# Causal mask of the self-attention scores: coarse part carried in spare rows of the stacked operands, diagonal part as 32-row matmuls

A Trainium2 kernel in raw Bass, reviewed for correctness before it was run.

## The reference

~~~python
import numpy as np
import jax
import jax.numpy as jnp
def _softmax(x, axis=-1):
    return jax.nn.softmax(x, axis=axis)
def _gelu(x):
    return jax.nn.gelu(x, approximate=True)
def _silu(x):
    return jax.nn.silu(x)
def _sigmoid(x):
    return jax.nn.sigmoid(x)
def _layernorm(x, axis=-1, eps=1e-05):
    m = jnp.mean(x, axis=axis, keepdims=True)
    v = jnp.var(x, axis=axis, keepdims=True)
    return (x - m) / jnp.sqrt(v + eps)
def _scatter_add(tgt, idx, src, axis=0):
    return tgt.at[idx].add(src)
def _segment_sum(src, seg, n):
    return jax.ops.segment_sum(src, seg, n)
kernel_name = 'mk_decoder_preln_d1_seqx_r8_3f6fa4'
def setup_inputs(seed: int=0):
    np.random.seed(seed)
    _w = jnp.asarray
    def _rec_inputs():
        import jax
        import jax.numpy as jnp
        _rk = jax.random.key(seed)
        x = 0.0002417 + 0.9998 * jax.random.normal(jax.random.fold_in(_rk, 1), (16, 256, 128), jnp.float32)
        _lenS = 256 - jax.random.randint(jax.random.fold_in(_rk, 7), (16,), 0, max(1, 256 // 4) + 1, jnp.int32)
        _lenS2 = 64 - jax.random.randint(jax.random.fold_in(_rk, 8), (16,), 0, max(1, 64 // 4) + 1, jnp.int32)
        _ctx_1024P = jax.random.normal(jax.random.fold_in(_rk, 11), (16, 16, 128), jnp.float32)
        _ctx_1024c = jax.random.dirichlet(jax.random.fold_in(_rk, 511), 0.3 * jnp.ones((16,), jnp.float32), (16, 64))
        _ctx_1024t = jnp.einsum('bsk,bkd->bsd', _ctx_1024c, _ctx_1024P)
        _ctx_1024t = _ctx_1024t * jax.lax.rsqrt(jnp.mean(jnp.square(_ctx_1024t)) + 1e-12) * 0.953939
        ctx_1024 = 7.22013e-05 + 1.00017 * (_ctx_1024t + 0.3 * jax.random.normal(jax.random.fold_in(_rk, 611), (16, 64, 128), jnp.float32))
        return (x, ctx_1024)
    x, ctx_1024 = _rec_inputs()
    def _L0_attn_setup():
        import jax, jax.numpy as jnp
        import numpy as np
        NUM_HEADS = 16
        LN_EPS = 1e-05
        key = jax.random.key(seed)
        ks = jax.random.split(key, 5)
        B, S, E = (4, 128, 128)
        x = jax.random.normal(ks[0], (B, S, E), dtype=jnp.float32)
        Wq = jax.random.normal(ks[1], (E, E), dtype=jnp.float32) * E ** (-0.5)
        Wk = jax.random.normal(ks[2], (E, E), dtype=jnp.float32) * E ** (-0.5)
        Wv = jax.random.normal(ks[3], (E, E), dtype=jnp.float32) * E ** (-0.5)
        Wo = jax.random.normal(ks[4], (E, E), dtype=jnp.float32) * E ** (-0.5)
        gamma = jnp.ones((E,), dtype=jnp.float32)
        beta = jnp.zeros((E,), dtype=jnp.float32)
        return {'x': x, 'Wq': Wq, 'Wk': Wk, 'Wv': Wv, 'Wo': Wo, 'gamma': gamma, 'beta': beta}
    _L0_attn_all = _L0_attn_setup()
    _L0_attn_in = {k: v for k, v in _L0_attn_all.items() if k in ('Wq', 'Wk', 'Wv', 'Wo', 'gamma', 'beta')}
    del _L0_attn_all
    def _L0_xattn_setup():
        import jax, jax.numpy as jnp
        import numpy as np
        D_MODEL = 128
        B, S = (4, 256)
        key = jax.random.key(seed)
        ks = jax.random.split(key, 10)
        s = 1.0 / np.sqrt(D_MODEL)
        return {'k': jax.random.normal(ks[0], (B, S, D_MODEL), jnp.float32), 'v': jax.random.normal(ks[1], (B, S, D_MODEL), jnp.float32), 'q': jax.random.normal(ks[2], (B, S, D_MODEL), jnp.float32), 'Wk': jax.random.normal(ks[3], (D_MODEL, D_MODEL), jnp.float32) * s, 'Wv': jax.random.normal(ks[4], (D_MODEL, D_MODEL), jnp.float32) * s, 'bv': jnp.zeros((D_MODEL,), jnp.float32), 'Wq': jax.random.normal(ks[5], (D_MODEL, D_MODEL), jnp.float32) * s, 'bq': jnp.zeros((D_MODEL,), jnp.float32), 'Wo': jax.random.normal(ks[6], (D_MODEL, D_MODEL), jnp.float32) * s, 'bo': jnp.zeros((D_MODEL,), jnp.float32)}
    _L0_xattn_all = _L0_xattn_setup()
    _L0_xattn_in = {k: v for k, v in _L0_xattn_all.items() if k in ('Wk', 'Wv', 'bv', 'Wq', 'bq', 'Wo', 'bo')}
    del _L0_xattn_all
    def _L0_ffn_setup():
        import jax, jax.numpy as jnp
        import numpy as np
        ALPHA = 1.5
        TEMP = 1.0
        N_ITER = 25
        THRESH = 1e-09
        def entmax_bisect(X, alpha=ALPHA, n_iter=N_ITER):
            d = X.shape[-1]
            inv_am1 = 1.0 / (alpha - 1.0)
            Xs = X * (alpha - 1.0)
            max_val = jnp.max(Xs, axis=-1, keepdims=True)
            tau_lo = max_val - 1.0
            tau_hi = max_val - (1.0 / d) ** (alpha - 1.0)
            f_lo = jnp.sum(jnp.maximum(Xs - tau_lo, 0.0) ** inv_am1, axis=-1, keepdims=True) - 1.0
            def body(i, carry):
                tau_lo, dm, _ = carry
                dm = dm * 0.5
                tau_m = tau_lo + dm
                f_m = jnp.sum(jnp.maximum(Xs - tau_m, 0.0) ** inv_am1, axis=-1, keepdims=True) - 1.0
                tau_lo = jnp.where(f_m * f_lo >= 0.0, tau_m, tau_lo)
                return (tau_lo, dm, tau_m)
            dm0 = tau_hi - tau_lo
            _, _, tau_m = jax.lax.fori_loop(0, n_iter, body, (tau_lo, dm0, tau_lo))
            p = jnp.maximum(Xs - tau_m, 0.0) ** inv_am1
            return p / jnp.sum(p, axis=-1, keepdims=True)
        key = jax.random.key(seed)
        ks = jax.random.split(key, 8)
        B, S, D, E = (2, 128, 128, 8)
        F = 4 * D
        return {'x': jax.random.normal(ks[0], (B, S, D), jnp.float32), 'Wr': jax.random.normal(ks[1], (D, E), jnp.float32) * 0.02, 'br': jnp.zeros((E,), jnp.float32), 'W1': jax.random.normal(ks[2], (E, D, F), jnp.float32) * 0.02, 'b1': jnp.zeros((E, F), jnp.float32), 'W2': jax.random.normal(ks[3], (E, F, D), jnp.float32) * 0.02, 'b2': jnp.zeros((E, D), jnp.float32)}
    _L0_ffn_all = _L0_ffn_setup()
    _L0_ffn_in = {k: v for k, v in _L0_ffn_all.items() if k in ('Wr', 'br', 'W1', 'b1', 'W2', 'b2')}
    del _L0_ffn_all
    return {'x': x, 'ctx_1024': ctx_1024, 'L0_attn_Wq': _L0_attn_in['Wq'], 'L0_attn_Wk': _L0_attn_in['Wk'], 'L0_attn_Wv': _L0_attn_in['Wv'], 'L0_attn_Wo': _L0_attn_in['Wo'], 'L0_attn_gamma': _L0_attn_in['gamma'], 'L0_attn_beta': _L0_attn_in['beta'], 'L0_xattn_Wk': _L0_xattn_in['Wk'], 'L0_xattn_Wv': _L0_xattn_in['Wv'], 'L0_xattn_bv': _L0_xattn_in['bv'], 'L0_xattn_Wq': _L0_xattn_in['Wq'], 'L0_xattn_bq': _L0_xattn_in['bq'], 'L0_xattn_Wo': _L0_xattn_in['Wo'], 'L0_xattn_bo': _L0_xattn_in['bo'], 'L0_ffn_Wr': _L0_ffn_in['Wr'], 'L0_ffn_br': _L0_ffn_in['br'], 'L0_ffn_W1': _L0_ffn_in['W1'], 'L0_ffn_b1': _L0_ffn_in['b1'], 'L0_ffn_W2': _L0_ffn_in['W2'], 'L0_ffn_b2': _L0_ffn_in['b2']}
def reference(x, ctx_1024, L0_attn_Wq, L0_attn_Wk, L0_attn_Wv, L0_attn_Wo, L0_attn_gamma, L0_attn_beta, L0_xattn_Wk, L0_xattn_Wv, L0_xattn_bv, L0_xattn_Wq, L0_xattn_bq, L0_xattn_Wo, L0_xattn_bo, L0_ffn_Wr, L0_ffn_br, L0_ffn_W1, L0_ffn_b1, L0_ffn_W2, L0_ffn_b2):
    import jax
    import jax.numpy as jnp
    def _L0_attn_ref(x, Wq, Wk, Wv, Wo, gamma, beta):
        import jax, jax.numpy as jnp
        import numpy as np
        NUM_HEADS = 16
        LN_EPS = 1e-05
        B, S, E = x.shape
        H = NUM_HEADS
        D = E // H
        scale = 1.0 / D ** 0.5
        q = x @ Wq.T
        k = x @ Wk.T * scale
        v = x @ Wv.T
        qh = q.reshape(B, S, H, D)
        kh = k.reshape(B, S, H, D)
        qk = jnp.einsum('bthd,bshd->bhts', qh, kh)
        causal = jnp.tril(jnp.ones((S, S), dtype=bool))
        qk = jnp.where(causal, qk, -jnp.inf)
        attn = jax.nn.softmax(qk, axis=-1)
        vh = v.reshape(B, S, D, H)
        qkv = jnp.einsum('bsdh,bhts->bthd', vh, attn)
        qkv = qkv.reshape(B, S, E)
        mu = jnp.mean(qkv, axis=-1, keepdims=True)
        var = jnp.mean(jnp.square(qkv - mu), axis=-1, keepdims=True)
        ln = (qkv - mu) * jax.lax.rsqrt(var + LN_EPS) * gamma + beta
        return ln @ Wo.T
    def _L0_xattn_ref(k, v, q, Wk, Wv, bv, Wq, bq, Wo, bo):
        import jax, jax.numpy as jnp
        import numpy as np
        D_MODEL = 128
        B, S = (4, 256)
        kp = jnp.einsum('bsd,ed->bse', k, Wk)
        vp = jnp.einsum('bsd,ed->bse', v, Wv) + bv
        qp = jnp.einsum('bsd,ed->bse', q, Wq) + bq
        scale = 1.0 / jnp.sqrt(jnp.float32(kp.shape[-1]))
        scores = jnp.einsum('bqd,bkd->bqk', qp, kp) * scale
        probs = jax.nn.softmax(scores, axis=-1)
        ctx = jnp.einsum('bqk,bkd->bqd', probs, vp)
        return jnp.einsum('bqd,ed->bqe', ctx, Wo) + bo
    def _L0_ffn_ref(x, Wr, br, W1, b1, W2, b2):
        import jax, jax.numpy as jnp
        import numpy as np
        ALPHA = 1.5
        TEMP = 1.0
        N_ITER = 25
        THRESH = 1e-09
        def entmax_bisect(X, alpha=ALPHA, n_iter=N_ITER):
            d = X.shape[-1]
            inv_am1 = 1.0 / (alpha - 1.0)
            Xs = X * (alpha - 1.0)
            max_val = jnp.max(Xs, axis=-1, keepdims=True)
            tau_lo = max_val - 1.0
            tau_hi = max_val - (1.0 / d) ** (alpha - 1.0)
            f_lo = jnp.sum(jnp.maximum(Xs - tau_lo, 0.0) ** inv_am1, axis=-1, keepdims=True) - 1.0
            def body(i, carry):
                tau_lo, dm, _ = carry
                dm = dm * 0.5
                tau_m = tau_lo + dm
                f_m = jnp.sum(jnp.maximum(Xs - tau_m, 0.0) ** inv_am1, axis=-1, keepdims=True) - 1.0
                tau_lo = jnp.where(f_m * f_lo >= 0.0, tau_m, tau_lo)
                return (tau_lo, dm, tau_m)
            dm0 = tau_hi - tau_lo
            _, _, tau_m = jax.lax.fori_loop(0, n_iter, body, (tau_lo, dm0, tau_lo))
            p = jnp.maximum(Xs - tau_m, 0.0) ** inv_am1
            return p / jnp.sum(p, axis=-1, keepdims=True)
        B, S, D = x.shape
        xt = x.reshape(B * S, D)
        logits = (xt @ Wr + br) / TEMP
        gates = entmax_bisect(logits)
        gates = jnp.where(gates > THRESH, gates, 0.0)
        h = jax.nn.relu(jnp.einsum('td,edf->etf', xt, W1) + b1[:, None, :])
        y = jnp.einsum('etf,efd->etd', h, W2) + b2[:, None, :]
        out = jnp.einsum('etd,te->td', y, gates)
        return out.reshape(B, S, D)
    x = x + _L0_attn_ref(_layernorm(x, axis=-1), L0_attn_Wq, L0_attn_Wk, L0_attn_Wv, L0_attn_Wo, L0_attn_gamma, L0_attn_beta)
    x = x + _L0_xattn_ref(ctx_1024, ctx_1024, _layernorm(x, axis=-1), L0_xattn_Wk, L0_xattn_Wv, L0_xattn_bv, L0_xattn_Wq, L0_xattn_bq, L0_xattn_Wo, L0_xattn_bo)
    x = x + _L0_ffn_ref(_layernorm(x, axis=-1), L0_ffn_Wr, L0_ffn_br, L0_ffn_W1, L0_ffn_b1, L0_ffn_W2, L0_ffn_b2)
    return x
_drawn_inputs = setup_inputs
def setup_inputs(seed=0):
    import zlib
    import numpy as np
    out = dict(_drawn_inputs(seed))
    spreads = {'L0_attn_gamma': (1.0, 0.2),
     'L0_attn_beta': (0.0, 0.1),
     'L0_xattn_bv': (0.0, 0.1),
     'L0_xattn_bq': (0.0, 0.445),
     'L0_xattn_bo': (0.0, 0.1),
     'L0_ffn_br': (0.0, 0.676),
     'L0_ffn_b1': (0.0, 0.8),
     'L0_ffn_b2': (0.0, 0.326)}
    factors = {'L0_ffn_Wr': 3.372, 'L0_ffn_W1': 3.408, 'L0_ffn_W2': 2.718}
    for name, (base, spread) in spreads.items():
        noise = np.random.default_rng([zlib.crc32(name.encode()), seed]).standard_normal(out[name].shape)
        drawn = base * np.exp(spread * noise) if base else spread * noise
        out[name] = jnp.asarray(drawn.astype(out[name].dtype))
    for name, factor in factors.items():
        out[name] = (out[name] * factor).astype(out[name].dtype)
    return out
~~~

## The kernel before

This version passed the check below.

Parts that the change does not touch are left out, as marked.

~~~python
import concourse.bass as bass
from concourse import mybir
from contextlib import ExitStack
from typing import NamedTuple
F32 = mybir.dt.float32
F32R = mybir.dt.float32r
BF16 = mybir.dt.bfloat16
ALU = mybir.AluOpType
ACT = mybir.ActivationFunctionType
AX = mybir.AxisListType
P = 128
B, S, E = 16, 256, 128
C = 64
H, D = 16, 8
NE, F = 8, 512
FB = F // P
TOK = 2 * S
NT = TOK // P
NP = B * S // TOK
NG, NJ = 4, 4
ROWS = 4 * D
VW = 32
LN_EPS = 1e-5
K_SCALE = float(D) ** -0.5
C_SCALE = float(E) ** -0.5
MASKED = -1e30
YB = 3
PG = 3
CHUNKS = NE * FB
HB = 3
EARLY = 4
LAG = 2
SLOTS = CHUNKS + LAG + 16
# ... lines 34 to 42 left out
Z_STEPS = [
# ... lines 44 to 69 left out
A_STEPS = [
# ... lines 71 to 105 left out
X_STEPS = [
# ... lines 107 to 122 left out
G_STEPS = [
    Step("YT", 0, "m", pe=13.51, dve=13.01, sp=0.5),
]
FIRST = [
# ... lines 127 to 129 left out
    Step("masks", 0, "-", pool=0.25),
    Step("xwv", 0, "t", pe=0.25, act=0.5, dve=1.75),
    Step("constants", 0, "-", pool=0.5),
    Step("Q", 0, "u", pe=0.5, act=0.75, dve=0.5),
    Step("K", 0, "y", pe=0.75, act=1, dve=0.75, sp=0.25),
    Step("xwk", 0, "v", pe=1, act=1.25, dve=1.5),
    Step("SZ", 1, "-", dve=1, pool=0.75),
    Step("V", 0, "s", pe=1.25, dve=1.25),
    Step("cT", 0, "m", pe=1.5, act=1.5, dve=2),
    Step("wr", 0, "y", pe=1.75, act=2, dve=3.5),
    Step("kp", 0, "u", pe=2, act=1.75, dve=3.75),
    Step("MAX", 0, "s", pe=2.25, dve=2.25),
    Step("w1r", 0, "-", act=2.25, pool=1),
    Step("MAX", 1, "t", pe=2.5, dve=2.5),
    Step("w1r", 1, "-", act=2.5, pool=1.25),
    Step("MAX", 2, "s", pe=2.75, dve=2.75),
    Step("w1r", 2, "-", act=2.75, pool=1.5),
    Step("MAX", 3, "t", pe=3, dve=3),
    Step("w1r", 3, "-", act=3, pool=1.75),
    Step("MAX", 4, "s", pe=3.25, dve=3.25),
    Step("pairs", 0, "-", act=3.5, dve=5.5),
    Step("MAX", 5, "t", pe=3.5, dve=4),
    Step("MAX", 6, "s", pe=3.75, dve=4.25),
    Step("MAX", 7, "t", pe=4, dve=4.5),
    Step("MAX", 8, "s", pe=4.25, dve=4.75),
# ... lines 155 to 262 left out
TABLES = ("wo", "gwo", "xwk", "xwv", "xwo", "bias", "wr", "cT", "kp", "vp", "ka", "vo", "w1")
BY_HI = ("xwk", "xwv", "xwo", "wr", "cT", "kp", "vp", "ka", "vo", "w1")
FILL = {("MAX", 0): 2, ("MAX", 1): 2, ("MAX", 2): 2, ("MAX", 5): 2, ("MAX", 6): 2, ("MAX", 9): 3, ("MAX", 13): 3, ("MAX", 14): 1, ("MAX", 16): 5, ("MAX", 19): 4, ("MAX", 22): 3, ("MAX", 23): 4, ("MT", 0): 1, ("MT", 1): 1, ("MT", 3): 4, ("PT", 1): 1, ("SC", 0): 1, ("SC", 2): 5, ("SC", 4): 3, ("SC", 5): 1, ("SC", 8): 1, ("SC", 11): 2, ("SC", 16): 2, ("SC", 17): 2, ("SC", 18): 2, ("SC", 19): 5, ("T1", 0): 2, ("T2", 0): 2, ("T2", 1): 2, ("T3", 0): 1, ("XO", 1): 1, ("bias", 0): 1, ("cT", 0): 5, ("gwo", 0): 5, ("kp", 0): 3, ("vp", 0): 2, ("w1", 0): 2, ("w1", 6): 2, ("w1", 7): 1, ("xwk", 0): 3, ("xwv", 0): 4}
PER = {"T1": 1, "Q": 1, "K": 1, "V": 1, "MAX": 12, "MT": 2, "SC": 16}
BUFFERS = "stmuvy"
NO_BUFFER = "-"
class Phase:
    KINDS = [("W", "A", "Z"), ("X", "A", "Z"), ("X", "A", "Z", "G"), ("X", "A", "G"), ("X", "G"), ("G",)]
    LOOP, ROUNDS = 2, NP - 3
    def __init__(self, kind, g=None, f=None, a=None, z=None):
        self.g, self.f, self.a, self.z = g, f, a, z
        self.parts = self.KINDS[kind]
# ... lines 275 to 293 left out
    def in_order(self, engine):
        place = Step._fields.index(engine)
        return sorted([s for s in self.all if s[place] is not None], key=lambda s: s[place])
    def fill(self, step):
        return self.before[step.buf] + self.order[step.buf].index(step[0:2])
    def find(self, name, n=0):
# ... lines 300 to 306 left out
    def chain(self, h):
        return "ab"[h]
    def steps(self, engine, slot, late=None):
        place = Step._fields.index(engine)
        return [s for s in self.in_order(engine)
# ... lines 312 to 320 left out
def bass_decoder_layer(nc, x, ctx_in, wq, wk, wv, wo, gamma, beta, xwk, xwv, xbv, xwq, xbq, xwo, xbo,
# ... lines 322 to 326 left out
    with ctx:
        def sb(name, shape, dt=F32):
            return ctx.enter_context(nc.sbuf_tensor(name, shape, dt))
        def ps(name, shape):
            return ctx.enter_context(nc.psum_tensor(name, shape, F32))
        def sem(name):
            return ctx.enter_context(nc.semaphore(name))
# ... lines 334 to 371 left out
        q_hi, q_lo, k_hi, k_lo = (qk[:, n, :] for n in range(4))
        stacks = sb("stacks", [P, 2, NG, TOK], F32R)
        qs, ks = stacks[:, 0], stacks[:, 1]
        v_t = sb("v_t", [P, NT, H, VW])
        negmax = sb("negmax", [P, NT, H])
        nm_hi, nm_lo = q_hi[0:H, :], q_lo[0:H, :]
        prob = sb("prob", [P, PG, NJ, 3 * P])
        attT = sb("attT", [P, 2, 2, S])
        rden = sb("rden", [P, NT, H])
# ... lines 381 to 393 left out
        w_in = sums[:, :, :, :].rearrange("p a k e -> p (a k) e")
        fT_hi = sb("fT_hi", [P, TOK], F32R)
        fT_lo = sb("fT_lo", [P, TOK], F32R)
        xT_hi, xT_lo = ({n: w[:, k * P:(k + 1) * P] for k, n in enumerate(("xwk", "xwv", "xwo"))}
                        for w in (fT_hi, fT_lo))
        h_hi = sb("h_hi", [P, HB, TOK], F32R)
        h_lo = sb("h_lo", [P, HB, TOK], F32R)
        with nc.sbuf_tensor("uT", [P, 2, TOK], F32R) as uT:
            uT_hi, uT_lo = uT[:, 0, :], uT[:, 1, :]
        y_sb = sb("y_sb", [P, YB, TOK])
        br_row = x1[0:1, 2, E // 2:E // 2 + NE]
        acc = sb("acc", [P, TOK])
        gate_b = sb("gate_b", [P, NE, TOK])
        stage = gate_b
        c_in = prob[:, 0, :, :].rearrange("p j t -> p (j t)")[:, 0:NP * E].rearrange("p (n e) -> p n e", e=E)
        b1_pairs = w2_lo[:, CHUNKS - 8:CHUNKS, :].rearrange("p c e -> p (c e)")
        xbo_pair, centre_r, share_r, ones_r = (w2_hi[:, CHUNKS - 4 + k, :] for k in range(4))
        whole = prob[:, 1, :, :].rearrange("p j t -> p (j t)")[:, 0:2 * F + E]
        (cT_hi, kp_hi, vp_hi), (cT_lo, kp_lo, vp_lo) = ([w[:, k, :] for k in range(3)] for w in (h_hi, h_lo))
        xs = sb("xs", [P, NT, NE])
        lmax = sb("lmax", [P, NT])
        below = sb("below", [P, NT, NE])
        over = sb("over", [P, NT * NE, NE])
        excess = sb("excess", [P, NT, NE])
        moments = sb("moments", [P, 3, NT, NE])
# ... lines 419 to 429 left out
        gate = sb("gate", [P, NT, NE])
        sbuf_s = ps("sbuf_s", [P, NJ, TOK])
        sbuf_m = ps("sbuf_m", [P, TOK])
        h_ps = ps("h_ps", [P, 2, TOK])
        y_ps = ps("y_ps", [P, TOK])
        ps_of = {"s": sbuf_s[:, 0, :], "t": sbuf_s[:, 2, :], "m": sbuf_m[:, :],
                 "u": h_ps[:, 0, :], "v": h_ps[:, 1, :], "y": y_ps[:, :]}
        halves = {"s": sbuf_s[:, 0:2, :], "t": sbuf_s[:, 2:4, :]}
        x_loaded = sem("x_loaded")
        xr_loaded = sem("xr_loaded")
# ... lines 440 to 462 left out
        dve_step = sem("dve_step")
        pool_step = sem("pool_step")
        full = {b: sem(f"full_{b}") for b in BUFFERS}
        free = {b: sem(f"free_{b}") for b in BUFFERS}
        var_made = {k: sem(f"var_made_{k}") for k in "zab"}
        vareps_made = {k: sem(f"vareps_made_{k}") for k in "zab"}
        rstd_made = {k: sem(f"rstd_made_{k}") for k in "zab"}
        normed = {k: sem(f"normed_{k}") for k in "zab"}
        hi_made = {k: sem(f"hi_made_{k}") for k in "zab"}
        stacked = sem("stacked")
        nm_stacked = [sem(f"nm_stacked_{b}") for b in range(2)]
        nm_cleared = sem("nm_cleared")
        pool_turn = sem("pool_turn")
        sp_turn = sem("sp_turn")
        prob_made = sem("prob_made")
        cmax_made = {k: sem(f"cmax_made_{k}") for k in "ab"}
        h_full = sem("h_full")
        hhi_made = sem("hhi_made")
        hlo_made = sem("hlo_made")
        second_done = sem("second_done")
        excess_made = sem("excess_made")
        y_made = sem("y_made")
        summed = sem("summed")
        g_spread = [sem(f"g_spread_{k}") for k in range(NE // 2)]
        kept_made = sem("kept_made")
# ... lines 488 to 492 left out
        def filled(eng, ph, step):
            eng.wait_ge(full[step.buf], ph.fill(step) + 1)
        def drained(eng, ph, name, n=0):
            step = ph.find(name, n)
            eng.wait_ge(free[step.buf], ph.fill(step) + 1)
        def words(ap):
            return ap.bitcast(F32)
        def pair_of_heads(n):
            return prob[:, n % 16 // 2 % PG, 2 * (n % 2):2 * (n % 2) + 2, :]
        def blocks(ap, first):
            b = ap.rearrange("p (c t) -> p c t", t=P)
            return b[:, 0:3:2, :] if first else b[:, 1, :]
        def stack_order(ap, u):
            return ap.rearrange("p (j d u v) -> p u j v d", d=D, u=2, v=2)[:, u]
        def head_order(ap, u):
            return ap.rearrange("p (u j v d) -> p u j v d", j=NJ, v=2, d=D)[:, u]
        def as_w2(ap):
            return ap.rearrange("p n f -> p (n f)").rearrange("p (c d) -> p c d", d=E)
        SPLIT = {"T1": ("z", 0, 3), "Q": ("z", 1, 3), "K": ("z", 2, 3),
                 "TA": ("a", 0, 4), "T2": ("a", 1, 4), "PT": ("a", 2, 4), "T3": ("a", 3, 4)}
        SPLIT_BUF = {"T1": (tT_hi, tT_lo), "Q": (q_hi, q_lo), "K": (k_hi, k_lo), "TA": (tT_hi, tT_lo),
                     "T2": (tT_hi, tT_lo), "PT": (cpT_hi, cpT_lo), "T3": (fT_hi, fT_lo)}
        SPLIT_SCALE = {"K": K_SCALE}
        SPLIT_PLUS = ("TA", "T2", "T3")
        SPLIT_HALVES = ("TA", "T2", "PT", "T3")
        STACK_DMAS = 6
        Y_USER = [max(k for k in range(-NE, e) if (k % NE) % YB == e % YB) for e in range(NE)]
        SQUARE = {"wo": 3, "xwk": 4, "xwv": 5, "xwo": 6}
        def hi_wait(eng, ph, s):
            k, at, n = SPLIT[s.name]
            pair = ph.z_pair(s.name, s.n) if k == "z" else ph.a
            eng.wait_ge(hi_made[k if k == "z" else ph.chain(s.n)], pair * n + at + 1)
        def z_rows(ph, n):
            return (uT_hi, uT_lo) if ph.first and n else (tT_hi[:, :], tT_lo[:, :])
        def split_bufs(ph, s):
            return z_rows(ph, s.n) if s.name == "T1" else [v[:, :] for v in SPLIT_BUF[s.name]]
        def split_words(ph, s):
            if s.name not in SPLIT_HALVES:
                return slice(0, TOK)
            ks = ph.tiles(s.n)
            return slice(ks[0] * P, (ks[-1] + 1) * P)
        @block.sync
        def _(sp):
            def row(v):
                return v.rearrange("(a e) -> a e", a=1)
            sp.dma_start(x_t[:, :, :], x_v[:, 0:NT, :]).then_inc(x_loaded, 16)
            for n, w in enumerate([wq, wk, wv]):
                sp.dma_start(w_in[:, n, :], w).then_inc(wq_loaded, 16)
            for n, v in enumerate([gamma, beta, xbv, xbq]):
                sp.dma_start(vec_rows[n:n + 1, :], row(v)).then_inc(wq_loaded, 16)
            for n, w in enumerate([wo, xwk, xwv, xwo, xwq]):
                sp.dma_start(w_in[:, 3 + n, :], w).then_inc(w_loaded, 16)
            sp.dma_start(bias_rows[:, :], b2).then_inc(w_loaded, 16)
# ... lines 546 to 549 left out
            def stack_rows(ph, n):
                drained(sp, ph, "Q", n)
                for r, src in enumerate((q_hi, q_lo, q_hi)):
                    sp.dma_start(words(qs[r:P:4, :, :]), words(src)).then_inc(stacked, 16)
                sp.sem_inc(sp_turn, 1)
                drained(sp, ph, "K", n)
                for r, src in enumerate((k_hi, k_hi, k_lo)):
                    sp.dma_start(words(ks[r:P:4, :, :]), words(src)).then_inc(stacked, 16)
            def nm_rows(ph, n):
                drained(sp, ph, "MT", n)
                b = n % 2
                t = slice(b * S, (b + 1) * S)
                for r, src in enumerate((nm_hi, nm_lo)):
                    sp.dma_start(words(qs[3 + 4 * r:P:ROWS, :, t]), words(src[:, t])).then_inc(nm_stacked[b], 16)
            def spread_gates(ph):
                drained(sp, ph, "GT")
                sp.sem_inc(sp_turn, 1)
                if ph.g is not None:
                    sp.wait_ge(summed, ph.f * NE)
                for e in range(NE):
                    sp.dma_start(gate_b[:, e, :], gT[e:P:NE, :].unsqueeze(1).to_broadcast([P // NE, NE, TOK]))\
                      .then_inc(g_spread[e // 2], 16)
            def step(ph, s):
                name, n = s[0:2]
                if name == "K":
                    stack_rows(ph, n)
                if name == "MT":
                    nm_rows(ph, n)
                if (name, n) == ("SC", 15):
                    filled(sp, ph, s)
                    for r in range(2):
                        sp.dma_start(words(qs[3 + 4 * r:P:ROWS, :, :]).rearrange("p g (a b) -> p (g a) b", b=P),
                                     zeros[:, :, :].to_broadcast([NJ, NG * NT, P]))\
                          .then_inc(nm_cleared, 16)
                if name == "GT":
                    spread_gates(ph)
                if name == "YT":
                    drained(sp, ph, name, n)
                    sp.dma_start(out_v[:, bass.ts(ph.g, NT), :], kept).then_inc(stored, 16)
                if name == "XL":
                    sp.wait_ge(hi_made["z"], (ph.z + n) * 3 - 2)
                    sp.dma_start(x_t[:, :, :], x_v[:, bass.ts(ph.z + n, NT), :]).then_inc(x_loaded, 16)
                if name == "RL":
                    if ph.f is not None:
                        sp.wait_ge(var_made["a"], (ph.a * 3 - 1) * NT)
                    sp.dma_start(x_r[:, :, :], x_v[:, bass.ts(ph.a, NT), :]).then_inc(xr_loaded, 16)
                if name == "w1L":
                    sp.dma_start(stage[:, :, :], w1.rearrange("n d f -> d n f")).then_inc(w1_loaded, 16)
                    sp.dma_start(whole[:, 2 * F:2 * F + E], row(xbo).to_broadcast([P, E])).then_inc(b_loaded, 16)
                    sp.dma_start(whole[:, 0:2 * F], b1.rearrange("(a n) f -> a (n f)", n=2).unsqueeze(1)
                                 .to_broadcast([NE // 2, 32, 2 * F])).then_inc(b_loaded, 16)
                if name == "w2L":
                    sp.wait_ge(w1_lo_made, NE // 2)
# ... lines 603 to 611 left out
        def _(pool):
            pool.memset(ident[:, :], 0.0).then_inc(ident_made, 1)
            pool.wait_ge(ident_made, 1)
            pool.affine_select(out=ident[:, :], in_=ident[:, :], compare_op=ALU.not_equal, fill=1.0, base=0,
                               pattern=[[-1, P]], channel_multiplier=1).then_inc(ident_made, 1)
            pool.memset(eps_t[:, :], LN_EPS).then_inc(mask_base, 1)
            pool.memset(minus_half[:, :], -0.5).then_inc(mask_base, 1)
            pool.memset(half[:, :], 0.5).then_inc(mask_base, 1)
            pool.memset(minus_one[:, :], -1.0).then_inc(mask_base, 1)
            pool.wait_ge(mask_base, 4)
            pool.memset(causal[:, :, :], 0.0).then_inc(mask_base, 1)
            pool.tensor_copy(ident_bf[:, :], ident[:, :]).then_inc(filler_made, 1)
            pool.wait_ge(mask_base, 5)
            pool.affine_select(out=causal[:, :, :], in_=causal[:, :, :], compare_op=ALU.is_ge, fill=MASKED,
                               base=0, pattern=[[0, NG], [-1, P]], channel_multiplier=1).then_inc(filler_made, 1)
            steps_done = [0]
            def mark(ins):
# ... lines 629 to 632 left out
            def constants():
# ... lines 634 to 636 left out
                pool.wait_ge(mask_base, 7)
                pool.affine_select(out=centre, in_=centre, compare_op=ALU.not_equal, fill=1.0 - 1.0 / P,
                                   base=0, pattern=[[-1, P]], channel_multiplier=1).then_inc(base_made, 1)
                pool.wait_ge(base_made, 3)
                pool.tensor_copy(centre_r, centre).then_inc(base_made, 1)
                pool.tensor_copy(share_r, share).then_inc(base_made, 1)
                pool.tensor_copy(ones_r, ones).then_inc(base_made, 1)
            def masks():
                pool.memset(words(qs[:, :, :]), 0.0).then_inc(const_made, 1)
                pool.memset(words(ks[:, :, :]), 1.0).then_inc(const_made, 1)
                pool.memset(v_t[:, :, :, :], 0.0).then_inc(mask_base, 1)
                pool.wait_ge(mask_base, 6)
                pool.memset(v_t[:, :, :, D:D + 1], 1.0).then_inc(const_made, 1)
                pool.memset(cp[:, :, :], 0.0).then_inc(const_made, 1)
                pool.memset(zeros[:, :, :], 0.0).then_inc(const_made, 1)
            def mask(ph, s):
                drained(pool, ph, "SC", s.n)
                pool.sem_inc(pool_turn, 1)
                v = pair_of_heads(s.n)[:, :, 0:2 * P]
                pool.affine_select(out=v, in_=v, compare_op=ALU.is_ge, fill=0.0, base=0,
                                   pattern=[[0, 2], [0, 2], [1, P]], channel_multiplier=-1).then_inc(prob_made, 1)
            def inverse_deviation(k, at, ks, on):
                w = slice(ks[0], ks[-1] + 1)
                pool.wait_ge(var_made[on], at * NT + NT)
                pool.tensor_tensor(vareps[k][:, w], mv[k][:, w, 1], eps_t[:, w], ALU.add).then_inc(vareps_made[on], 1)
                pool.tensor_tensor(drop0[k][:, w], mv[k][:, w, 0], minus_one[:, w], ALU.mult).then_inc(vareps_made[on], 1)
                pool.wait_ge(vareps_made[on], at * 3 + 2)
                pool.tensor_tensor(rstd[k][:, w], vareps[k][:, w], minus_half[:, w], ALU.pow).then_inc(vareps_made[on], 1)
                pool.wait_ge(vareps_made[on], at * 3 + 3)
                pool.tensor_tensor(drop[k][:, w], drop0[k][:, w], rstd[k][:, w], ALU.mult).then_inc(rstd_made[on], 1)
            def sum_of_eight(out, src, rows):
                mark(pool.tensor_tensor(halves4[:, 0:rows, :], src[:, :, 0:4], src[:, :, 4:8], ALU.add))
                settle()
                mark(pool.tensor_tensor(halves2[:, 0:rows, :], halves4[:, 0:rows, 0:2], halves4[:, 0:rows, 2:4], ALU.add))
                settle()
                mark(pool.tensor_tensor(out, halves2[:, 0:rows, 0], halves2[:, 0:rows, 1], ALU.add))
                settle()
            count, first, second = power[:, 0, :], power[:, 1, :], power[:, 2, :]
            def threshold(ph, n):
                if n == 0:
                    pool.wait_ge(excess_made, ph.f + 1)
                    pool.sem_inc(pool_turn, 1)
                    mark(pool.tensor_scalar(moments[:, 0, :, :], excess[:, :, :], 1.0, None, ALU.is_lt))
                    settle()
                    mark(pool.tensor_tensor(moments[:, 1, :, :], moments[:, 0, :, :], below[:, :, :], ALU.mult))
# ... lines 682 to 686 left out
                if n == 1:
                    mark(pool.tensor_scalar(disc[:, 0, :], second, 1.0, None, ALU.subtract))
                    mark(pool.tensor_tensor(disc[:, 1, :], first, first, ALU.mult))
                    mark(pool.tensor_tensor(part[:, :, :], below[:, :, :],
                                            count.unsqueeze(2).to_broadcast([P, NT, NE]), ALU.mult))
                    settle()
                    mark(pool.tensor_tensor(disc[:, 2, :], disc[:, 0, :], count, ALU.mult))
                    settle()
                    mark(pool.tensor_tensor(disc[:, 0, :], disc[:, 1, :], disc[:, 2, :], ALU.subtract))
                    settle()
                    mark(pool.tensor_scalar(disc[:, 1, :], disc[:, 0, :], 0.0, None, ALU.max))
                    settle()
                    mark(pool.tensor_tensor(root[:, :], disc[:, 1, :], half[:, :], ALU.pow))
                    settle()
                    mark(pool.tensor_tensor(bound[:, :], first, root[:, :], ALU.subtract))
                    settle()
                if n == 2:
                    mark(pool.tensor_tensor(part2[:, :, :], part[:, :, :],
                                            bound[:, :].unsqueeze(2).to_broadcast([P, NT, NE]), ALU.subtract))
                    settle()
                    mark(pool.tensor_scalar(part[:, :, :], part2[:, :, :], 0.0, None, ALU.max))
                    settle()
                    mark(pool.tensor_tensor(part2[:, :, :], part[:, :, :], part[:, :, :], ALU.mult))
                    settle()
                    sum_of_eight(mass[:, :], part2[:, :, :], NT)
                    pool.sem_inc(gate_turn, 1)
            def weigh(ph, e):
                y = y_sb[:, e % YB, :]
                pool.wait_ge(y_made, ph.f * NE + e + 1)
                pool.wait_ge(g_spread[e // 2], ph.f * 32 + 32)
                if e == 0:
                    if ph.g is not None:
                        filled(pool, ph, ph.find("YT"))
                    pool.tensor_tensor(acc[:, :], y, gate_b[:, e, :], ALU.mult).then_inc(summed, 1)
                else:
                    mark(pool.tensor_tensor(y, y, gate_b[:, e, :], ALU.mult))
                    settle()
                    pool.wait_ge(summed, ph.f * NE + e)
                    pool.tensor_tensor(acc[:, :], acc[:, :], y, ALU.add).then_inc(summed, 1)
            def step(ph, s):
                name, n = s[0:2]
                if name == "SC":
                    mask(ph, s)
                if name == "SZ":
# ... lines 731 to 741 left out
                if name == "w1r":
                    c = slice(2 * n, 2 * n + 2)
                    pool.wait_ge(w1_hi_made, n + 1)
                    pool.tensor_tensor(w1_lo[:, c, :], stage[:, c, :], w1_hi[:, c, :], ALU.subtract).then_inc(w1_lo_made, 1)
                if name == "w2":
                    c = slice(8 * n, 8 * n + 8)
                    pool.wait_ge(w2_hi_made, n + 1)
                    pool.tensor_tensor(w2_lo[:, c, :], as_w2(stage[:, :, :])[:, c, :], w2_hi[:, c, :],
                                       ALU.subtract).then_inc(w2_lo_made, 1)
                if name == "masks":
                    masks()
                if name == "constants":
                    constants()
            def body(ph):
                for t in range(SLOTS):
                    for s in ph.steps("pool", t):
                        step(ph, s)
                settle()
                pool.sem_inc(pool_turn, 1)
                pool.sem_clear(pool_step)
                steps_done[0] = 0
            run_phases(pool, body)
        @block.tensor
        def _(pe):
            def three(out_ap, w_hi, w_lo, m_hi, m_lo, start=True, stop=True):
                pe.matmul(out_ap, w_hi, m_lo, start=start, stop=False)
                pe.matmul(out_ap, w_lo, m_hi, start=False, stop=False)
                return pe.matmul(out_ap, w_hi, m_hi, start=False, stop=stop)
            pe.wait_ge(ident_made, 2)
            pe.wait_ge(wq_loaded, 16 * 7)
            for n in range(3):
                pe.transpose(sbuf_s[:, n, 0:P], w_in[:, n, :], ident[:, :])
            pe.transpose(sbuf_s[:, 3, 0:4], vec_rows[:, :], ident[0:4, 0:4]).then_inc(set_full, 1)
            pe.wait_ge(filler_made, 2)
            pe.wait_ge(set_free, 1)
            def transposes(dst, src, ks=range(NT)):
                for k in ks:
                    last = pe.transpose(dst[:, k * P:(k + 1) * P], src[:, k, :], ident[:, :])
                return last
            def centred(dst, w, bias_row, at):
                pe.matmul(dst, centre, w, start=True, stop=False)
                return pe.matmul(dst, share[at:at + 1, :], bias_row, start=False, stop=True)
            def project_rows(dst, t_hi, t_lo, w_hi, w_lo, ks=range(NT)):
                for k in ks:
                    w = slice(k * P, (k + 1) * P)
                    last = three(dst[:, w], t_hi[:, w], t_lo[:, w], w_hi, w_lo)
                return last
            def keep_clock(dst):
                pe.matmul(dst, ident_bf[:, :], causal[:, :, :], start=True, stop=True)
            def heads_of(ph, n):
                return range(NJ) if ph.f is not None else range(2 * (n % 2), 2 * (n % 2) + 2)
            def max_scores(ph, m):
                pair, n = ph.z_pair("MAX", m), m % 12
                b, kind = divmod(n // 2, 3)
                tile = 2 * b + (kind > 0)
                js = heads_of(ph, n)
                if n == 0:
                    pe.wait_ge(stacked, (pair + 1) * 16 * STACK_DMAS)
                    if ph.first and pair == 0:
                        pe.wait_ge(const_made, 5)
                    else:
                        pe.wait_ge(nm_cleared, pair * 32)
                gs, width = (range(NG), P) if kind == 0 else (range(2 * kind - 2, 2 * kind), S)
                for at, g in enumerate(gs):
                    for j in js:
                        r = slice(ROWS * j, ROWS * (j + 1))
                        pe.matmul(sbuf_s[:, j, at * width:(at + 1) * width],
                                  qs[r, g, tile * P:(tile + 1) * P], ks[r, g, b * S:b * S + width],
                                  start=(at == 0), stop=True, skip_group_check=(at > 0))
                for j in js:
                    diagonal = sbuf_s[:, j, :].rearrange("p (g s) -> p g s", s=width)[:, :, width - P:width]
                    last = pe.matmul(diagonal, ident_bf[:, :], causal[:, 0:len(gs), :],
                                     start=False, stop=True, skip_group_check=True)
                    if j == 1 and len(js) == NJ:
                        last.then_inc(full["s"], 1)
                return last
            def scores(ph, n):
                pair, n = ph.sc_pair(n), n % 16
                js = heads_of(ph, n)
                b, g = divmod(n // 2, NG)
                if n % 8 == 0:
                    pe.wait_ge(nm_stacked[b], pair * 32 + 32)
                for first in (True, False):
                    for j in js:
                        r = slice(ROWS * j, ROWS * (j + 1))
                        k0, q0, w = (0, 0, S) if first else (P, P, P)
                        last = pe.matmul(blocks(sbuf_s[:, j, 0:3 * P], first), ks[r, g, b * S + k0:b * S + k0 + P],
                                         qs[r, g, b * S + q0:b * S + q0 + w], start=True, stop=True)
                        if not first and j == 1 and len(js) == NJ:
                            last.then_inc(full["s"], 1)
                return last
            def values(ph, n, dst):
                b, u = divmod(n, 2)
                for v in range(2):
                    pe.wait_ge(prob_made, ph.a * 16 + 4 * n + 2 * v + 2)
                    for first in (True, False):
                        tile = v_t[:, 2 * b + (not first), :, :].rearrange("p h w -> p (h w)")
                        for j in range(NJ):
                            o = dst[VW * j:VW * (j + 1), :]
                            c = ((2 * u * NJ) + 2 * j + v) * VW - v * VW // 2
                            last = pe.matmul(o[:, 0:S] if first else o[:, P:S], tile[:, c:c + VW],
                                             blocks(prob[:, (2 * n + v) % PG, j, :], first),
                                             start=first and v == 0, stop=True, skip_group_check=not (first and v == 0))
                return last
            def step(ph, s):
                name, n, buf = s[0:3]
                quad = name in ("MAX", "SC") and ph.f is not None
                if quad and n % 2:
                    return
                before = ph.fill(s)
                if not (isinstance(before, int) and before == 0):
                    pe.wait_ge(free[buf], before)
                dst = ps_of[buf]
                if ph.f is None:
                    for _ in range(FILL.get((name, n), 0)):
                        keep_clock(dst)
# ... lines 858 to 870 left out
                if quad:
                    odd = ph.find(name, n + 1)
                    behind = ph.fill(odd)
                    if not (isinstance(behind, int) and behind == 0):
                        pe.wait_ge(free["t"], behind)
                    buf = "t"
# ... lines 877 to 965 left out
                if name == "vo":
# ... lines 967 to 970 left out
                    for k in range(NT):
                        w = slice(k * P, (k + 1) * P)
                        three(dst[:, w], vp_hi[:, w], vp_lo[:, w], xT_hi["xwo"], xT_lo["xwo"], stop=False)
                        last = pe.matmul(dst[:, w], ones_r[0:2, :], xbo_pair[0:2, :], start=False, stop=True)
                last.then_inc(full[buf], 1)
            def first_product(ph, c):
                e, fb = divmod(c, FB)
# ... lines 978 to 1005 left out
        def _(act):
# ... lines 1007 to 1010 left out
            act.activation(wT_hi[:, 2, :].rearrange("p (h d) -> p h d", d=D),
                           sbuf_s[:, 2, 0:P].rearrange("p (d h) -> p h d", h=H), ACT.Copy)
            act.activation(vec[:, :], sbuf_s[:, 3, 0:4], ACT.Copy).then_inc(set_hi, 1)
            def table(ph, s):
                name, n, buf = s[0:3]
# ... lines 1016 to 1038 left out
                ins.then_inc(table_hi, 1)
            def normalise(k, at, out, src, ks, on):
                act.wait_ge(rstd_made[on], at + 1)
                for n in ks:
                    ins = act.activation(out[:, n, :], src[:, n, :], ACT.Identity,
# ... lines 1044 to 1126 left out
        def _(dve):
# ... lines 1128 to 1154 left out
            def table(ph, s):
# ... lines 1156 to 1189 left out
                ins.then_inc(free[buf], 1)
            def statistics(k, src, ks, on):
                for n in ks:
                    mark(dve.bn_stats(st6[k][:, n, :], src[:, n, :]))
                settle()
                for n in ks:
                    dve.bn_aggr(mv[k][:, n, :], st6[k][:, n, :]).then_inc(var_made[on], NT // len(ks))
            def step(ph, s):
                name, n, buf = s[0:3]
# ... lines 1199 to 1243 left out
                if name == "MAX":
# ... lines 1245 to 1249 left out
                    dve.tensor_reduce(negmax[:, tile, :].rearrange("p (j g) -> p j g", g=NG)[:, j:j + 2, gs],
                                      halves[buf].rearrange("p j (g s) -> p j g s", g=NG if kind == 0 else 2),
                                      AX.X, ALU.max, negate=True).then_inc(free[buf], 1)
                if name == "MT":
                    filled(dve, ph, s)
# ... lines 1255 to 1258 left out
                if name == "BT":
# ... lines 1260 to 1263 left out
                    dve.tensor_tensor(att[:, n, :].rearrange("p (h d) -> p h d", d=D), v[:, :, 0:D],
                                      rden[:, n, :].unsqueeze(2).to_broadcast([P, H, D]), ALU.mult).then_inc(free[buf], 1)
                if name == "WO":
                    filled(dve, ph, s)
# ... lines 1268 to 1271 left out
                if name == "XS":
                    filled(dve, ph, s)
                    ks = slice(ph.tiles(n)[0], ph.tiles(n)[-1] + 1)
                    dve.tensor_reduce(cmax[:, ks], src[:, 0:NT * C].rearrange("p (k c) -> p k c", c=C)[:, ks, :], AX.X,
                                      ALU.max, negate=True).then_inc(cmax_made[ph.chain(n)], 1)
                if name == "XO":
                    settle()
# ... lines 1279 to 1315 left out
            def gates(ph):
# ... lines 1317 to 1325 left out
                dve.tensor_copy(gate_r[:, :, :].rearrange("p k (r e) -> p k r e", e=NE),
                                gate[:, :, :].unsqueeze(2).to_broadcast([P, NT, P // NE, NE])).then_inc(gate_made, 1)
            def hidden_lo(ph, c):
                dve.wait_ge(hhi_made, ph.f * CHUNKS + c + 1)
# ... lines 1330 to 1341 left out
_INS = ["x", "ctx_1024", "L0_attn_Wq", "L0_attn_Wk", "L0_attn_Wv", "L0_attn_Wo", "L0_attn_gamma", "L0_attn_beta",
        "L0_xattn_Wk", "L0_xattn_Wv", "L0_xattn_bv", "L0_xattn_Wq", "L0_xattn_bq", "L0_xattn_Wo", "L0_xattn_bo",
        "L0_ffn_Wr", "L0_ffn_br", "L0_ffn_W1", "L0_ffn_b1", "L0_ffn_W2", "L0_ffn_b2"]
_OUTS = [((B, S, E), "float32")]
def kernel(**inputs):
# ... lines 1347 to 1352 left out
    for name in _INS:
        a = _np.ascontiguousarray(inputs[name])
        arrays[f"in_{name}_dram"] = a
        args.append(nc.dram_tensor(f"in_{name}_dram", a.shape, _mybir.dt.from_np(a.dtype), kind="ExternalInput").ap())
    for i, (shape, dtype) in enumerate(_OUTS):
        dt = _mybir.dt.from_np(_np.dtype(dtype))
        args.append(nc.dram_tensor(f"out_{i}_dram", shape, dt, kind="ExternalOutput").ap())
# ... lines 1360 to 1363 left out
~~~

## The change

Six of every 32 rows of `qs` and `ks` carried nothing. They now hold cell indicators and `MASKED` steps, so the score matmul itself masks every 32x32 cell above the diagonal. In the phases that handle four heads at once, only the diagonal cells still need a mask. Sixteen K=32 matmuls add it, rotating over the four PSUM banks so that the row tiles can overlap, in place of four full-array matmuls.

~~~diff
--- before.py
+++ after.py
@@ -138,8 +138,9 @@
     Step("cT", 0, "m", pe=1.5, act=1.5, dve=2),
     Step("wr", 0, "y", pe=1.75, act=2, dve=3.5),
     Step("kp", 0, "u", pe=2, act=1.75, dve=3.75),
     Step("MAX", 0, "s", pe=2.25, dve=2.25),
+    Step("cells", 0, "-", pool=0.99),
     Step("w1r", 0, "-", act=2.25, pool=1),
     Step("MAX", 1, "t", pe=2.5, dve=2.5),
     Step("w1r", 1, "-", act=2.5, pool=1.25),
     Step("MAX", 2, "s", pe=2.75, dve=2.75),
@@ -402,8 +403,9 @@
             uT_hi, uT_lo = uT[:, 0, :], uT[:, 1, :]
         y_sb = sb("y_sb", [P, YB, TOK])
         br_row = x1[0:1, 2, E // 2:E // 2 + NE]
         acc = sb("acc", [P, TOK])
+        cell_rows = acc[0:ROWS, :].rearrange("p (a s) -> p a s", a=2)
         gate_b = sb("gate_b", [P, NE, TOK])
         stage = gate_b
         c_in = prob[:, 0, :, :].rearrange("p j t -> p (j t)")[:, 0:NP * E].rearrange("p (n e) -> p n e", e=E)
         b1_pairs = w2_lo[:, CHUNKS - 8:CHUNKS, :].rearrange("p c e -> p (c e)")
@@ -471,8 +473,10 @@
         hi_made = {k: sem(f"hi_made_{k}") for k in "zab"}
         stacked = sem("stacked")
         nm_stacked = [sem(f"nm_stacked_{b}") for b in range(2)]
         nm_cleared = sem("nm_cleared")
+        cells_made = sem("cells_made")
+        cells_loaded = sem("cells_loaded")
         pool_turn = sem("pool_turn")
         sp_turn = sem("sp_turn")
         prob_made = sem("prob_made")
         cmax_made = {k: sem(f"cmax_made_{k}") for k in "ab"}
@@ -515,8 +519,10 @@
         SPLIT_SCALE = {"K": K_SCALE}
         SPLIT_PLUS = ("TA", "T2", "T3")
         SPLIT_HALVES = ("TA", "T2", "PT", "T3")
         STACK_DMAS = 6
+        CELL = 32
+        CELL_DMAS = 8
         Y_USER = [max(k for k in range(-NE, e) if (k % NE) % YB == e % YB) for e in range(NE)]
         SQUARE = {"wo": 3, "xwk": 4, "xwv": 5, "xwo": 6}
         def hi_wait(eng, ph, s):
             k, at, n = SPLIT[s.name]
@@ -560,8 +566,16 @@
                 b = n % 2
                 t = slice(b * S, (b + 1) * S)
                 for r, src in enumerate((nm_hi, nm_lo)):
                     sp.dma_start(words(qs[3 + 4 * r:P:ROWS, :, t]), words(src[:, t])).then_inc(nm_stacked[b], 16)
+            def spread_cells():
+                sp.wait_ge(cells_made, 5)
+                for j in range(NJ):
+                    r = slice(ROWS * j + 11, ROWS * (j + 1), 4)
+                    for a, dst in enumerate((qs, ks)):
+                        sp.dma_start(words(dst[r, :, :]).rearrange("p g (b s) -> p (g b) s", s=S),
+                                     cell_rows[11:ROWS:4, a, :].unsqueeze(1).to_broadcast([6, 2 * NG, S]))\
+                          .then_inc(cells_loaded, 16)
             def spread_gates(ph):
                 drained(sp, ph, "GT")
                 sp.sem_inc(sp_turn, 1)
                 if ph.g is not None:
@@ -580,8 +594,10 @@
                     for r in range(2):
                         sp.dma_start(words(qs[3 + 4 * r:P:ROWS, :, :]).rearrange("p g (a b) -> p (g a) b", b=P),
                                      zeros[:, :, :].to_broadcast([NJ, NG * NT, P]))\
                           .then_inc(nm_cleared, 16)
+                    if ph.first:
+                        spread_cells()
                 if name == "GT":
                     spread_gates(ph)
                 if name == "YT":
                     drained(sp, ph, name, n)
@@ -648,8 +664,22 @@
                 pool.wait_ge(mask_base, 6)
                 pool.memset(v_t[:, :, :, D:D + 1], 1.0).then_inc(const_made, 1)
                 pool.memset(cp[:, :, :], 0.0).then_inc(const_made, 1)
                 pool.memset(zeros[:, :, :], 0.0).then_inc(const_made, 1)
+            def cells():
+                u, v = (cell_rows[:, a, :] for a in range(2))
+                at = [[3 * CELL, 2], [1, P]]
+                back = [[-3 * CELL, 2], [-1, P]]
+                pool.memset(u, 1.0).then_inc(cells_made, 1)
+                pool.memset(v, MASKED).then_inc(cells_made, 1)
+                pool.wait_ge(cells_made, 2)
+                pool.affine_select(out=u, in_=u, compare_op=ALU.is_ge, fill=0.0, base=88, pattern=at,
+                                   channel_multiplier=-8).then_inc(cells_made, 1)
+                pool.affine_select(out=v, in_=v, compare_op=ALU.is_ge, fill=0.0, base=88 - CELL, pattern=at,
+                                   channel_multiplier=-8).then_inc(cells_made, 1)
+                pool.wait_ge(cells_made, 4)
+                pool.affine_select(out=u, in_=u, compare_op=ALU.is_ge, fill=0.0, base=CELL - 1 - 88, pattern=back,
+                                   channel_multiplier=8).then_inc(cells_made, 1)
             def mask(ph, s):
                 drained(pool, ph, "SC", s.n)
                 pool.sem_inc(pool_turn, 1)
                 v = pair_of_heads(s.n)[:, :, 0:2 * P]
@@ -714,8 +744,10 @@
                 y = y_sb[:, e % YB, :]
                 pool.wait_ge(y_made, ph.f * NE + e + 1)
                 pool.wait_ge(g_spread[e // 2], ph.f * 32 + 32)
                 if e == 0:
+                    if ph.g is None:
+                        pool.wait_ge(cells_loaded, 16 * CELL_DMAS)
                     if ph.g is not None:
                         filled(pool, ph, ph.find("YT"))
                     pool.tensor_tensor(acc[:, :], y, gate_b[:, e, :], ALU.mult).then_inc(summed, 1)
                 else:
@@ -751,8 +783,10 @@
                 if name == "masks":
                     masks()
                 if name == "constants":
                     constants()
+                if name == "cells":
+                    cells()
             def body(ph):
                 for t in range(SLOTS):
                     for s in ph.steps("pool", t):
                         step(ph, s)
@@ -800,21 +834,33 @@
                     if ph.first and pair == 0:
                         pe.wait_ge(const_made, 5)
                     else:
                         pe.wait_ge(nm_cleared, pair * 32)
+                    if ph.first and pair == 1:
+                        pe.wait_ge(cells_loaded, 16 * CELL_DMAS)
                 gs, width = (range(NG), P) if kind == 0 else (range(2 * kind - 2, 2 * kind), S)
                 for at, g in enumerate(gs):
                     for j in js:
                         r = slice(ROWS * j, ROWS * (j + 1))
                         pe.matmul(sbuf_s[:, j, at * width:(at + 1) * width],
                                   qs[r, g, tile * P:(tile + 1) * P], ks[r, g, b * S:b * S + width],
                                   start=(at == 0), stop=True, skip_group_check=(at > 0))
+                if ph.f is not None:
+                    for t in range(NJ):
+                        for r in (1, 2, 3, 0):
+                            j = (r + NJ - 1 - t) % NJ
+                            c = slice(width - P + CELL * r, width - P + CELL * (r + 1))
+                            rows = slice(CELL * r, CELL * (r + 1))
+                            last = pe.matmul(sbuf_s[:, j, :].rearrange("p (g s) -> p g s", s=width)[:, :, c],
+                                             ident_bf[rows, :], causal[rows, 0:len(gs), rows],
+                                             start=False, stop=True, skip_group_check=True)
+                            if t == NJ - 1 and j == 1:
+                                last.then_inc(full["s"], 1)
+                    return last
                 for j in js:
                     diagonal = sbuf_s[:, j, :].rearrange("p (g s) -> p g s", s=width)[:, :, width - P:width]
                     last = pe.matmul(diagonal, ident_bf[:, :], causal[:, 0:len(gs), :],
                                      start=False, stop=True, skip_group_check=True)
-                    if j == 1 and len(js) == NJ:
-                        last.then_inc(full["s"], 1)
                 return last
             def scores(ph, n):
                 pair, n = ph.sc_pair(n), n % 16
                 js = heads_of(ph, n)
~~~

## The check

The check is the build for the chip, then a run in the instruction-level simulator with its race detector on. The run must end, and the outputs must be finite and agree with the reference within bounds. The ways it can end:

A. it passes
B. a data race: two accesses to the same memory (SBUF, PSUM or DRAM) that nothing orders, a PSUM bank conflict among them
C. a semaphore race: a wait that different increments can meet, or an increment or clear that is not ordered with a wait and can change what the wait sees
D. deadlock or hang: instructions wait on each other for ever, whether the build finds the cycle, the simulator stops, or the run times out
E. NaN or inf turns up in an output or on the way
F. wrong values: finite, but they differ from the reference by more than the check allows
G. a read of memory that was never written or still holds another tile's data, or an access out of bounds
H. the build refuses the kernel: no space, an operand or instruction that the hardware rules do not allow, or a check of the builder such as low-precision accumulation
I. the chip stops the program with an error

## The review, before the run

**Mask algebra.** For rows p = 11+4k, k = 0..5, the first two selects on `u` leave 1 where 0 <= 96a + i - 32k <= 31. Here a is the 128-token tile and i the position in it. `v` stays `MASKED` where 96a + i >= 32(k+1). Tile 0 cells are therefore numbered 0..3 and tile 1 cells 3..6.
- Number 3 is shared, but tile-0 queries never meet tile-1 keys: kind 0 has width P, and the second block of `scores` takes q0 = P.
- Tile-1 queries on tile-0 keys compare 3 or more against at most 3, so nothing is masked.
- Cell 6 needs no row.
- Products are 0 or -1e30. Phase 0 adds the old mask again and reaches about -2e30, which is finite.

**Spreading.** `11:ROWS:4` gives six rows on both sides. The destination `(g b) s` is 8 x 256, matching `[6, 2 * NG, S]`. These rows are disjoint from the q/k rows (0, 1, 2 mod 4) and from rows 3 and 7.

**Semaphores.**
- `cells_made`: 2 + 2 + 1 = 5, with waits at 2, 4 and 5, all raised by Pool in order.
- `cells_loaded`: 4 x 2 DMAs x 16 = 128 = `16 * CELL_DMAS`, and every wait asks for the full total.
- SP issues the spread after `filled(sp, ph, s)` for SC 15, so pair 0's reads of `qs`/`ks` are over. PE waits before MAX 12 in the first phase.
- No cycle: Pool's `cells` step waits only on its own work.

**Reuse of `acc`.** Its first later write in the code shown is `weigh` with e = 0 in the phase that has `f` but no `g`. That write waits for `cells_loaded`. Later phases keep the `YT` guard.

**Operands.** `ident_bf[rows, :]` against `causal[rows, 0:len(gs), rows]` adds the triangle to the 32 matching partitions and zero elsewhere. Columns `width - P + CELL * r` are right for widths 128 and 256. K=32 operands at partitions 0/32/64/96 were already in use.

**Least trusted: the new loop in `max_scores`.** With `j = (r + NJ - 1 - t) % NJ` and r in (1, 2, 3, 0), the bank order is:
- t=0: 0, 1, 2, 3
- t=1: 3, 0, 1, 2
- t=2: 2, 3, 0, 1
- t=3: 1, 2, 3, 0

The release is `if t == NJ - 1 and j == 1: last.then_inc(full["s"], 1)`. At t=3, j == 1 is the **first** of the four matmuls, and bank 0 gets its final cell (r=0) in the **last**. The old loop ran j = 0, 1, 2, 3, so j == 1 implied that bank 0 was finished. That no longer holds.

DVE's even MAX step works on buffer `s`. It reduces `halves["s"] = sbuf_s[:, 0:2, :]`, banks 0 and 1, on the strength of `full["s"]`. PE still has to issue (r=2, j=2), (r=3, j=3) and (r=0, j=0), and the last writes columns of bank 0 on all 128 partitions. Only `full["t"]`, raised after that matmul, covers the write. The DVE read and the PE write of bank 0 are therefore unordered. The Trainium skill's "PSUM — Partial Sum Buffer" page also makes simultaneous access to one bank and quadrant by two engines a collision. This recurs on every quad MAX, from the second phase on.

A second weakness lies in the same loop. Each t ends on the bank where the next begins: (r=0, j=3) then (r=1, j=3), then bank 2 twice, then bank 1 twice. These are adjacent matmuls on different row tiles. The same skill page says different row tiles must not write one bank at the same time, and nothing here separates them.

Without a detector the values might survive. A missed diagonal mask only raises the subtracted maximum, and the later Pool select still zeroes the probabilities. A race detector should report the unordered pair first.

Chances: A 4%, B 88%, C 2%, D 1%, E 1%, F 2%, G 0.5%, H 1%, I 0.5%.

Forecast: B

## The result

The version failed with a data race.

~~~text
PsumBankConflict: PSUM bank conflict (core 0): PE WRITE(sbuf_s) and the earlier PE WRITE(sbuf_s) both use PSUM bank 0, partitions 0-31, and nothing orders them: the earlier instruction is PE instruction #935 and engine PE is only synchronized with PE instructions through #916. PSUM collision: two Tensor Engine matmuls from different row tiles (stationary operands at SBUF partitions 0 and 32, tiling mode 32x128) write the same PSUM bank quadrant (partitions 0-127 and 0-127) without ordering. The PE array runs different row tiles of one tiling mode concurrently; on trn2 this is NRT error 1004 (PSUM_COLLISION) at 4 or more fp32 columns per matmul and silently wrong sums at 1-2 columns. Order the two with a semaphore wait, or put them on different banks. (neuron-cc's scheduler fences such pairs, in a pass concourse does not run; Tile serializes the accesses to each PSUM bank.)
Prior Instruction I-2429 :  PE Matmult out=[dt.float32@sbuf_s_set+384:[[2048, 128], [1, 128]]] in=[dt.float32r@stacks_set+3584:[[4096, 32], [1, 128]], dt.float32r@stacks_set+1536:[[4096, 32], [1, 128]]] start_tensor_calc=False stop_tensor_calc=True tile_size=(32, 128) tile_position=(0, 0) 
Current Instruction I-2433 :  PE Matmult out=[dt.float32@sbuf_s_set+32:[[2048, 128], [128, 4], [1, 32]]] in=[dt.bfloat16@causal_set+16416:[[512, 32], [128, 4], [1, 32]], dt.bfloat16@ident_bf_set+4096:[[128, 32], [1, 128]]] start_tensor_calc=False stop_tensor_calc=True tile_size=(32, 128) tile_position=(32, 0) 
~~~

## The repair

A later version passed the same check. Against the failing version:

~~~diff
--- before.py
+++ after.py
@@ -839,27 +839,27 @@
                         pe.wait_ge(cells_loaded, 16 * CELL_DMAS)
                 gs, width = (range(NG), P) if kind == 0 else (range(2 * kind - 2, 2 * kind), S)
                 for at, g in enumerate(gs):
                     for j in js:
                         r = slice(ROWS * j, ROWS * (j + 1))
                         pe.matmul(sbuf_s[:, j, at * width:(at + 1) * width],
                                   qs[r, g, tile * P:(tile + 1) * P], ks[r, g, b * S:b * S + width],
                                   start=(at == 0), stop=True, skip_group_check=(at > 0))
                 if ph.f is not None:
-                    for t in range(NJ):
-                        for r in (1, 2, 3, 0):
-                            j = (r + NJ - 1 - t) % NJ
-                            c = slice(width - P + CELL * r, width - P + CELL * (r + 1))
-                            rows = slice(CELL * r, CELL * (r + 1))
-                            last = pe.matmul(sbuf_s[:, j, :].rearrange("p (g s) -> p g s", s=width)[:, :, c],
-                                             ident_bf[rows, :], causal[rows, 0:len(gs), rows],
+                    for c in range(NJ):
+                        rows = slice(CELL * c, CELL * (c + 1))
+                        for j in js:
+                            t = slice(CELL * j, CELL * (j + 1))
+                            diagonal = sbuf_s[rows, j, :].rearrange("p (g s) -> p g s", s=width)
+                            last = pe.matmul(diagonal[:, :, width - P + CELL * c:width - P + CELL * (c + 1)],
+                                             ident_bf[t, t], causal[t, 0:len(gs), t],
                                              start=False, stop=True, skip_group_check=True)
-                            if t == NJ - 1 and j == 1:
+                            if c == NJ - 1 and j == 1:
                                 last.then_inc(full["s"], 1)
                     return last
                 for j in js:
                     diagonal = sbuf_s[:, j, :].rearrange("p (g s) -> p g s", s=width)[:, :, width - P:width]
                     last = pe.matmul(diagonal, ident_bf[:, :], causal[:, 0:len(gs), :],
                                      start=False, stop=True, skip_group_check=True)
                 return last
             def scores(ph, n):
                 pair, n = ph.sc_pair(n), n % 16
~~~

## Why

**The fault.** The new diagonal loop assigns row tiles to PSUM banks differently from the score matmuls just before it.

- The score matmuls use `r = slice(ROWS * j, ROWS * (j + 1))` and write `sbuf_s[:, j, ...]`, so row tile j writes bank j only.
- The diagonal matmuls take their operands from `rows = slice(CELL * r, CELL * (r + 1))` and write bank `j = (r + NJ - 1 - t) % NJ`. Over the four values of t, each row tile visits all four banks.

**From the code to the message.** The offsets identify both instructions.

- The prior one writes `sbuf_s_set+384`, which is bank 0 at 3 x 128: j = 0, at = 3, width 128. Its operands start at 3584 = 2048 + 3 x 512 (`ks`, g = 3, b = 0) and 1536 = 3 x 512 (`qs`, g = 3, tile 0). It is a kind-0 score matmul on row tile 0.
- The current one writes `sbuf_s_set+32` with 4 x 32 columns and reads `causal_set+16416` = 32 x 512 + 32. That is r = 1, and at t = 0 it gives j = (1 + 3 - 0) % 4 = 0. It is the first diagonal matmul of the step, on row tile 32 and bank 0.

Only the score matmuls for j = 1, 2, 3 stand between them in the code, which fits I-2429 and I-2433. No wait stands there either, and the tool says PE is synchronized only through #916. Both use tiling mode 32x128 and write all 128 partitions, so they share every quadrant of bank 0.

The old diagonal matmul used `ident_bf[:, :]`, the whole array, so it was not another row tile of the 32x128 mode. That version passed.

**Other pairs the message does not name.** Within the loop, t = 0 ends with r = 0 on bank 3 and t = 1 starts with r = 1 on bank 3. The same repeats on banks 2 and 1.

There is also an early release. At t = 3 the order of j is 1, 2, 3, 0, so `full["s"]` is raised before bank 0's last write, while DVE's MAX step reduces `sbuf_s[:, 0:2, :]`. This follows from the printed code, taking it that the left-out lines of that DVE step wait on `full["s"]`. The run stopped before it could show it.

**The repair.**
- `t = slice(CELL * j, CELL * (j + 1))` takes both operands from row tile j, so bank j again has a single row tile in this step. This line removes the reported fault.
- `sbuf_s[rows, j, :]` with `ident_bf[t, t]` goes with it. The operands now sit at row tile j while the result belongs in quadrant c, so the output is narrowed to that quadrant. `causal[t, 0:len(gs), t]` holds the same values as the old slice, because every diagonal 32x32 block carries the same triangle.
- Putting c outside and j inside makes `c == NJ - 1 and j == 1` come after bank 0's last write. That closes the early release, a separate fault.
- `for j in js` in place of the rotation covers the same four banks in this branch.

This is a cure and does not merely silence the check: the conflicting pairing no longer exists, and neighbouring matmuls in the new loop use different row tiles and banks. The spare-row mask, the `cells` semaphores and the `acc` reuse are unchanged in the version that passed.

**Not settled.** No run shows whether the early release alone would have been reported, or what the faulty version's values were. Keeping the rotation and fencing it with semaphores is not run.

## On a chip

Yes, this class does harm: the Trainium skill's "PSUM — Partial Sum Buffer" page reports error 1004 on trn2 when two row tiles of one tiling mode write one bank and quadrant at 4 or more fp32 columns, and here the diagonal matmuls write 64 or 128 and the score matmuls 128 or 256. Whether the reported pair would overlap in time, with three other matmuls between, is shown nowhere. By the code, the same-bank neighbours inside the loop have less to separate them.

## The review in hindsight

The letter was right, but the mechanism the review ranked first was not the one reported. It put the early `full["s"]` first and predicted "A race detector should report the unordered pair first". That pair holds by the code, but it comes only at t = 3, and the run had already stopped at the first matmul of the new loop.

The row-tile rule that decided the result appears as "A second weakness lies in the same loop". There the review checked only pairs within the loop, at the turns from one t to the next. It never compared the loop's first matmul with the score matmuls above it.

Two expressions would have shown this: `ROWS * j` writing bank j, then r = 1 writing bank 0. The line "K=32 operands at partitions 0/32/64/96 were already in use" is right as far as it goes, but the review did not go on to ask whether the old pairing of row tile and bank was kept.

## What to carry to other kernels

When matmuls with a small contraction are spread over row tiles, list the row tile and the PSUM bank of each one, including those issued just before the new loop. Two row tiles of one tiling mode must not write the same bank and quadrant unless something orders them. Fixing one row tile to each bank, and choosing the output quadrant through the column tile, passed here without any extra wait. When the loop order changes, also check that each release still follows the last write to every bank its reader takes.
